# A change to a kernel

A Trainium2 kernel in raw Bass. Each change is traced through the code before it is run; then its result is given, and at the end why.

## The inputs

From the reference program:

~~~python
kernel_name = 'mk_flamingo_gated_d1_seqx_r4_4ac406'
~~~

The reference program's inputs, by name, type and shape:

~~~text
x: float32 [128, 128, 256]
ctx_1024: float32 [128, 128, 256]
fside_Bx16xSxS2_0: float32 [128, 16, 128, 128]
g_xattn: float32 [1]
g_ffn: float32 [1]
L0_xattn_Wq: float32 [256, 256]
L0_xattn_bq: float32 [256]
L0_xattn_Aq: float32 [8, 256]
L0_xattn_Bq: float32 [256, 8]
L0_xattn_Wk: float32 [256, 256]
L0_xattn_bk: float32 [256]
L0_xattn_Ak: float32 [8, 256]
L0_xattn_Bk: float32 [256, 8]
L0_xattn_Wv: float32 [256, 256]
L0_xattn_bv: float32 [256]
L0_xattn_Av: float32 [8, 256]
L0_xattn_Bv: float32 [256, 8]
L0_ffn_Wg: float32 [256, 8]
L0_ffn_bg: float32 [8]
L0_ffn_W1: float32 [8, 256, 256]
L0_ffn_b1: float32 [8, 256]
L0_ffn_W2: float32 [8, 256, 256]
L0_ffn_b2: float32 [8, 256]
~~~

## The kernel

This version passes the check below. Parts that the changes do not touch are left out, as marked.

~~~python
from contextlib import ExitStack
import concourse.bass as bass
from concourse import mybir
F32 = mybir.dt.float32
I32 = mybir.dt.int32
BF16 = mybir.dt.bfloat16
ALU = mybir.AluOpType
ACT = mybir.ActivationFunctionType
AX = mybir.AxisListType
P = 128
N = 128
HID = 256
KC = HID // P
HEADS = 16
# ... lines 15 to 19 left out
TOKENS = N * P
U = 8
FT = 256
HALVES = FT // P
# ... lines 24 to 26 left out
LIST = EXPERTS * TOKENS + TILES * FT
PAIRS = [(0, 0), (0, 1), (0, 2), (1, 0), (1, 1), (2, 0)]
ROWS = D * len(PAIRS)
CELL = 32
# ... lines 31 to 35 left out
class At:
    def __init__(self, i, k, width):
        self.i, self.k, self.width = i, k, width
    def slot(self, m):
        return self.k % m
    def n(self, mul=1, add=0):
        v = self.k * mul + add
        return self.i * (self.width * mul) + v
    def per(self, m, mul=1, add=0):
        v = (self.k // m) * mul + add
        return self.i * (self.width // m * mul) + v
    def minus(self, lag):
        return At(self.i, self.k - lag, self.width)
    def reached(self, least):
        return not isinstance(self.i, int) or self.i * self.width + self.k >= least
# ... lines 51 to 59 left out
def flamingo_block(nc, x, ctx_in, bias, g_xattn, g_ffn, wqT, bq, aq, bqT, wkT, bk, ak, bkT, wvT, bv, av, bvT,
                   wg, bg, w1, w2, b2, consts, row_consts, ids_const, out):
    ctx = ExitStack()
    with ctx:
        def sb(name, shape, dt=F32):
            return ctx.enter_context(nc.sbuf_tensor(name, shape, dt))
        def sem(name):
            return ctx.enter_context(nc.semaphore(name))
        x2_dram = nc.dram_tensor("x2_dram", (TOKENS, HID), F32, kind="Internal").ap()
        list_dram = nc.dram_tensor("list_dram", (LIST, 1), I32, kind="Internal").ap()
# ... lines 70 to 76 stand in the diff
        iota = cst[:, C_IOTA:C_IOTA + 32].rearrange("p (j e) -> p j e", e=EXPERTS)
        ebase = cst[:, C_BASE:C_BASE + 32].rearrange("p (j e) -> p j e", e=EXPERTS)
        W = {w: sb(f"w{w}", [P, KC, HID]) for w in "qkv"}
        A = {w: sb(f"a{w}", [RANK, HID]) for w in "qkv"}
        B = {w: sb(f"b{w}", [RANK, HID]) for w in "qkv"}
        bq_col = sb("bq_col", [P, KC])
        bk_col = sb("bk_col", [P, KC])
        bv_row = sb("bv_row", [1, HID])
# ... lines 85 to 88 left out
        x_sb = sb("x_sb", [P, 8, HID])
        ctx_sb = sb("ctx_sb", [P, 4, HID])
        sc = sb("sc", [P, 4, HEADS * P])
        xn = sb("xn", [P, 2, HID])
        XT = sb("XT", [P, 2, 2 * KC, 2 * P])
        F = {w: sb(f"f{w}", [P, KC * 2 * P]) for w in "qk"}
        REST = {w: sb(f"rest{w}", [P, KC * 2 * P]) for w in "qk"}
        PART = {w: sb(f"part{w}", [P, 3, KC * 2 * P], BF16) for w in "qk"}
        ST = {w: sb(f"st{w}", [ROWS, 2, HEADS, 2 * P], BF16) for w in "qk"}
        V = sb("V", [P, 8, HEADS, CELL])
        PT = sb("PT", [P, 2, HEADS * P])
        OT = sb("OT", [P, HEADS // 4 * P])
        negmax = sb("negmax", [P, 2, HEADS])
        rden = sb("rden", [P, HEADS])
        x2 = sb("x2", [P, 2, HID])
        xn2 = sb("xn2", [P, 2, HID])
        x2T = sb("x2T", [P, 2, KC, P])
        st, mv = sb("st", [P, 2, 6]), sb("mv", [P, 2, 2])
        ve, rs = sb("ve", [P, 2, 1]), sb("rs", [P, 2, 1])
        L = sb("L", [P, 4, EXPERTS])
        lmax, key, pick = sb("lmax", [P, 4]), sb("key", [P, 4, EXPERTS]), sb("pick", [P, 4])
        OH = sb("OH", [P, 4, EXPERTS])
# ... lines 111 to 117 stand in the diff
        zero8 = sb("zero8", [1, EXPERTS])
        end = sb("end", [1, EXPERTS])
        past = sb("past", [1, TILES, EXPERTS])
        ptn = sb("ptn", [1, TILES, EXPERTS])
        e_f, s_f, b_f, ec_f = (sb(t, [1, TILES]) for t in ("e_f", "s_f", "b_f", "ec_f"))
        tile_e = sb("tile_e", [1, TILES], I32)
        tile_b = sb("tile_b", [1, TILES], I32)
        ids = sb("ids", [P, 8, HALVES], I32)
        idc = sb("idc", [P, 4, HALVES], I32)
        old_sc = sc[:].rearrange("p s c -> p (s c)")
        xg = old_sc[:, 0:8 * FT * KC].rearrange("p (s a h) -> p s a h", s=8, a=HALVES)
        w2_sb = old_sc[:, 8 * FT * KC:12 * FT * KC].rearrange("p (s w) -> p s w", s=4)
        xgn = sb("xgn", [P, 2, HALVES, HID])
        xgT = sb("xgT", [P, 2, KC, FT])
        hT = sb("hT", [P, 2, KC, FT])
        w1_sb = sb("w1_sb", [P, 4, KC * HID + KC])
        b2_sb = sb("b2_sb", [1, 4, HID])
        stg, mvg = sb("stg", [P, HALVES, 6]), sb("mvg", [P, HALVES, 2])
        veg, rsg = sb("veg", [P, HALVES]), sb("rsg", [P, HALVES])
        og = sb("og", [P, 2, HALVES, HID])
        bank = [ctx.enter_context(nc.psum_tensor(f"bank{i}", [P, 512], F32)) for i in range(8)]
        b_s, b_t = bank[0:2], bank[2:4]
        b_o, b_x, b_vk, b_q = bank[4], bank[5], bank[6], bank[7]
# ... lines 141 to 143 left out
        s_set = sem("s_set")
        s_list0 = sem("s_list0")
        s_setp, s_setd, s_seta, s_setg = sem("s_setp"), sem("s_setd"), sem("s_seta"), sem("s_setg")
        x_in = [sem(f"x_in{i}") for i in range(8)]
        ctx_inn = [sem(f"ctx_in{i}") for i in range(4)]
        bias_in = [sem(f"bias_in{i}") for i in range(4)]
        st_ok, mv_ok = [sem(f"st_ok{i}") for i in range(2)], [sem(f"mv_ok{i}") for i in range(2)]
        ve_ok, rs_ok, xn_ok, xn2_ok = (sem(t) for t in ("ve_ok", "rs_ok", "xn_ok", "xn2_ok"))
        xt_ready, xt_evac = sem("xt_ready"), sem("xt_evac")
        v_ready, v_evac = sem("v_ready"), sem("v_evac")
        q_ready, q_evac, k_ready, k_evac = sem("q_ready"), sem("q_evac"), sem("k_ready"), sem("k_evac")
        p0_ok, p1_ok, rest_ok, p2_ok = sem("p0_ok"), sem("p1_ok"), sem("rest_ok"), sem("p2_ok")
        qk_in = [sem(f"qk_in{i}") for i in range(2)]
        s_ready, s_used, max_ok, sub_ok = sem("s_ready"), sem("s_used"), sem("max_ok"), sem("sub_ok")
        tr_ready, pt_ready = sem("tr_ready"), sem("pt_ready")
        o_ready, o_used = sem("o_ready"), sem("o_used")
        ot_ready, ot_evac = sem("ot_ready"), sem("ot_evac")
        rden_ok, x2_ok = sem("rden_ok"), sem("x2_ok")
        x2_out = [sem(f"x2_out{i}") for i in range(2)]
        x2t_ready, x2t_evac = sem("x2t_ready"), sem("x2t_evac")
# ... lines 164 to 171 stand in the diff
        w2_in = [sem(f"w2_in{i}") for i in range(4)]
        idc_ok = sem("idc_ok")
        xg_in = [sem(f"xg_in{i}") for i in range(8)]
        stg_ok, mvg_ok, veg_ok, rsg_ok, xgn_ok = (sem(t) for t in ("stg_ok", "mvg_ok", "veg_ok", "rsg_ok", "xgn_ok"))
        gt_ready, gt_evac, h_ready, h_ok, y_ready, og_ok = (
            sem(t) for t in ("gt_ready", "gt_evac", "h_ready", "h_ok", "y_ready", "og_ok"))
        og_out = [sem(f"og_out{i}") for i in range(2)]
        SETUP_DMAS = 20
        x_seq = x.rearrange("(a n) s h -> n s (a h)", a=1)
        ctx_seq = ctx_in.rearrange("(a n) s h -> n s (a h)", a=1)
# ... lines 182 to 189 stand in the diff
        def seq(i, k, lag):
            t = At(i, k - lag, U)
            if isinstance(i, int) and not 0 <= i * U + k - lag < N:
                return None
            return t
        def tile(i, k, lag):
            t = At(i, k - lag, FU)
            if isinstance(i, int) and not 0 <= i * FU + k - lag < TILES:
                return None
            return t
        def norms_at(i, k):
            which = [n for n, lag in enumerate((-5, 2)) if seq(i, k, lag)]
            return (which[0], which[-1] + 1) if which else None
        @block.sync
        def _(sp):
            def load(dst, src):
                sp.dma_start(dst, src).then_inc(s_set, 16)
            load(cst[:], consts)
            load(row[:], row_consts)
            load(ids4[:], ids_const)
# ... lines 210 to 221 left out
            sp.wait_ge(s_setg, 1)
            sp.dma_start(list_dram.rearrange("(p c) o -> p (c o)", p=P), empty[:]).then_inc(s_list0, 16)
            def step(i, k):
                t = seq(i, k, -6)
                if t:
                    if t.reached(4):
                        sp.wait_ge(xt_ready, t.n(1, -3))
                        sp.nop(nofuse=True)
                    sp.dma_start(ctx_sb[:, t.slot(4), :], ctx_seq[t.n()]).then_inc(ctx_inn[t.slot(4)], 16)
                    if t.reached(8):
                        sp.wait_ge(x2_ok, t.n(1, -7))
                        sp.nop(nofuse=True)
                        sp.wait_ge(xn_ok, t.n(1, -7))
                        sp.nop(nofuse=True)
                    sp.dma_start(x_sb[:, t.slot(8), :], x_seq[t.n()]).then_inc(x_in[t.slot(8)], 16)
                t = seq(i, k, -2)
                if t and t.slot(2) == 0:
                    pair = t.k // 2 % 2
                    sp.wait_ge(p2_ok, t.per(2, 2, 2))
                    sp.nop(nofuse=True)
                    if t.reached(4):
                        sp.wait_ge(s_ready, t.n(4, -8))
                    sp.nop(nofuse=True)
                    for w, which in (("q", 0), ("k", 1)):
                        for r, parts in enumerate(PAIRS):
                            sp.dma_start(ST[w][D * r:D * r + D, pair].rearrange("d (h c) t -> d h (c t)", c=KC),
                                         PART[w][:, parts[which], :]).then_inc(qk_in[pair], 16)
                t = seq(i, k, 2)
                if t:
                    sp.wait_ge(x2_ok, t.n(1, 1))
                    sp.nop(nofuse=True)
                    sp.dma_start(x2_seq[t.n()], x2[:, t.slot(2), :]).then_inc(x2_out[t.slot(2)], 16)
                t = seq(i, k, -3)
                if t:
                    if t.reached(4):
                        sp.wait_ge(tr_ready, t.n(4, -12))
                        sp.nop(nofuse=True)
                    for h in range(0, HEADS, 8):
# ... lines 260 to 268 stand in the diff
                if t:
                    if t.reached(8):
                        sp.wait_ge(og_out[t.slot(2)], t.per(2, 16 * HALVES, -48 * HALVES))
                        sp.nop(nofuse=True)
                    b = sp.value_load(tile_b[0:1, bass.ds(t.n(), 1)], min_val=0, max_val=LIST - FT)
                    sp.dma_start(ids[:, t.slot(8), :],
                                 list_dram[bass.ds(b, FT), :].rearrange("(p a) o -> p (a o)", p=P)
                                 ).then_inc(ids_in[t.slot(8)], 16)
                t = tile(i, k, -2)
                if t:
                    if t.reached(4):
                        sp.wait_ge(y_ready, t.n(1, -3))
                        sp.nop(nofuse=True)
                    e = sp.value_load(tile_e[0:1, bass.ds(t.n(), 1)], min_val=0, max_val=EXPERTS - 1)
                    sp.dma_start(w1_sb[:, t.slot(4)], w1[e]).then_inc(w1_in[t.slot(4)], 16)
                    sp.dma_start(w2_sb[:, t.slot(4)], w2[e]).then_inc(w2_in[t.slot(4)], 16)
                    sp.dma_start(b2_sb[:, t.slot(4)], b2[bass.ds(e, 1), :]).then_inc(w2_in[t.slot(4)], 16)
            run_steps(sp, FFIRST, FLAST, FU, FLOOP, fstep)
            for q in og_out:
                sp.wait_ge(q, 16 * HALVES * TILES // 2)
        @block.gpsimd
        def _(pool):
            nc.gpsimd.memset(empty[:], NO_TOKEN).then_inc(s_setg, 1)
            nc.gpsimd.memset(V[:], 1.0).then_inc(s_setg, 1)
            pool.wait_ge(s_setd, 9)
            pool.wait_ge(s_list0, 16)
            def subtract_max(t, h):
                pool.wait_ge(max_ok, t.n(2, h + 1))
# ... lines 297 to 334 stand in the diff
            def fstep(i, k):
                t = tile(i, k, -3)
                if t:
                    pool.wait_ge(idc_ok, t.n(1, 1))
                    if t.reached(8):
                        pool.wait_ge(og_ok, t.n(1, -7))
                    pool.nop(nofuse=True)
                    for a in range(HALVES):
                        nc.gpsimd.indirect_dma_start(
# ... lines 344 to 354 stand in the diff
                    pool.nop(nofuse=True)
                    for a in range(HALVES):
                        nc.gpsimd.indirect_dma_start(
# ... lines 358 to 363 stand in the diff
            mm = nc.tensor.matmul
            pe.wait_ge(s_set, 16 * SETUP_DMAS)
            for n, w in enumerate("qkv"):
                for c in range(KC):
                    ins = mm(bank[n][:, c * HID:(c + 1) * HID], A[w][:, c * P:(c + 1) * P], B[w][:],
                             start=True, stop=True)
            ins.then_inc(s_setp, 1)
            pe.wait_ge(s_setd, 9)
            def scores(t, q):
                pair, tok = t.k // 2 % 2, P * t.slot(2)
                if q == 0 and t.slot(2) == 0:
                    pe.wait_ge(qk_in[pair], t.per(4, 32 * len(PAIRS), 32 * len(PAIRS)))
                if q >= 2 or t.reached(1):
                    pe.wait_ge(s_used, t.n(4, q - 1))
                for h in range(4 * q, 4 * q + 4):
                    col = h % 8 * KC + h // 8
                    ins = mm(b_s[q % 2][:, P * (h % 4):P * (h % 4) + P], ST["q"][:, pair, col, tok:tok + P],
                             ST["k"][:, pair, col, tok:tok + P], start=True, stop=True)
                ins.then_inc(s_ready, 1)
            def turn(t, q):
                if q % 2 == 0:
                    pe.wait_ge(sub_ok, t.n(2, q // 2 + 1))
                if q >= 2 or t.reached(1):
                    pe.wait_ge(pt_ready, t.n(4, q - 1))
                for h in range(4):
                    o = 512 * q + P * h
# ... lines 390 to 396 stand in the diff
                if prev:
                    turn(prev, 0)
                if fin:
                    pe.wait_ge(pt_ready, fin.n(4, 4))
                    if fin.reached(1):
                        pe.wait_ge(ot_evac, fin.n())
                    pe.wait_ge(xt_evac, nxt.n() if nxt else N)
                    for h in range(HEADS):
                        j = h % 4
                        ins = mm(b_x[CELL * j:CELL * j + CELL, P * (h // 4):P * (h // 4) + P],
# ... lines 407 to 418 stand in the diff
                    for g in range(HEADS // 4):
                        ins = nc.tensor.transpose(b_o[:, P * g:P * g + P], OT[:, P * g:P * g + P], ident)
                if gate:
                    pe.wait_ge(x2t_evac, gate.n(1, 1))
                    for c in range(KC):
                        ins = mm(log_ps, x2T[:, gate.slot(2), c, :], wg_sb[:, c, :],
                                 start=(c == 0), stop=(c == KC - 1))
                grp = seq(i, k, 5)
                if grp and grp.slot(4) == 3:
                    pe.wait_ge(cnt_ok, grp.per(4, 4, 4))
                    mm(pos_ps, tri, OH[:], start=True, stop=False)
                    ins = mm(pos_ps, ones, CNT[:, 0:4, :], start=False, stop=True)
                if ins:
                    ins.then_inc(o_ready, 1)
                if nxt:
                    pe.wait_ge(xn_ok, nxt.n(1, 1))
                    pe.wait_ge(ctx_inn[nxt.slot(4)], nxt.per(4, 16, 16))
                    if nxt.reached(1):
                        pe.wait_ge(xt_evac, nxt.n())
                    if fin:
                        pe.wait_ge(ot_evac, fin.n(1, 1))
                    for c in range(KC):
                        nc.tensor.transpose(b_x[:, c * P:c * P + P],
                                            xn[:, nxt.slot(2), c * P:c * P + P], ident)
                    for c in range(KC):
                        ins = nc.tensor.transpose(b_x[:, (KC + c) * P:(KC + c) * P + P],
                                                  ctx_sb[:, nxt.slot(4), c * P:c * P + P], ident)
                    ins.then_inc(xt_ready, 1)
                if cur:
# ... lines 448 to 462 stand in the diff
                    if nxt.reached(1):
                        pe.wait_ge(v_evac, nxt.n())
                    if nxt.reached(2):
                        pe.wait_ge(k_evac, nxt.per(2))
                    mm(b_vk[:, 0:HID], ones[0:1, :], bv_row[:], start=True, stop=False)
                    for c in range(KC):
                        ins = mm(b_vk[:, 0:HID], XT[:, pair, KC + c, tok:tok + P], W["v"][:, c, :],
                                 start=False, stop=(c == KC - 1))
                    ins.then_inc(v_ready, 1)
                if cur:
                    scores(cur, 3)
                if prev:
                    turn(prev, 3)
                if nxt and nxt.slot(2) == 1:
                    if nxt.reached(2):
                        pe.wait_ge(q_evac, nxt.per(2))
                    if old:
                        pe.wait_ge(x2t_evac, old.n(1, 1))
                    for o in range(KC):
                        for c in range(KC):
# ... lines 483 to 494 stand in the diff
            def fstep(i, k):
                t = tile(i, k, 0)
                if t:
                    pe.wait_ge(gt_evac, t.n(1, 1))
                    pe.wait_ge(w1_in[t.slot(4)], t.per(4, 16, 16))
                    if t.reached(2):
                        pe.wait_ge(h_ok, t.n(1, -1))
                    for o in range(KC):
                        for c in range(KC):
                            ins = mm(bank[2 + t.slot(2)][:, FT * o:FT * o + FT],
                                     w1_sb[:, t.slot(4), c * HID + o * P:c * HID + o * P + P],
                                     xgT[:, t.slot(2), c, :], start=(c == 0), stop=(c == KC - 1))
                    ins.then_inc(h_ready, 1)
                t = tile(i, k, 1)
                if t:
                    pe.wait_ge(h_ok, t.n(1, 1))
                    pe.wait_ge(w2_in[t.slot(4)], t.per(4, 32, 32))
                    if t.reached(2):
                        pe.wait_ge(og_ok, t.n(1, -1))
                    for a in range(HALVES):
                        y_half = bank[6 + t.slot(2)][:, HID * a:HID * a + HID]
                        mm(y_half, ones[0:1, :], b2_sb[:, t.slot(4), :], start=True, stop=False)
                        for c in range(KC):
                            ins = mm(y_half, hT[:, t.slot(2), c, a * P:a * P + P],
                                     w2_sb[:, t.slot(4), c * HID:c * HID + HID], start=False, stop=(c == KC - 1))
                    ins.then_inc(y_ready, 1)
                t = tile(i, k, -1)
                if t:
                    pe.wait_ge(xgn_ok, t.n(HALVES, HALVES))
                    if t.reached(2):
                        pe.wait_ge(gt_evac, t.n(1, -1))
                    for c in range(KC):
                        for a in range(HALVES):
                            o = c * FT + a * P
                            ins = nc.tensor.transpose(bank[t.slot(2)][:, o:o + P],
                                                      xgn[:, t.slot(2), a, c * P:c * P + P], ident)
                    ins.then_inc(gt_ready, 1)
            run_steps(pe, FFIRST, FLAST, FU, FLOOP, fstep)
        @block.scalar
        def _(act):
            act.wait_ge(s_set, 16 * SETUP_DMAS)
# ... lines 536 to 558 stand in the diff
                    if nxt.reached(4):
# ... lines 560 to 577 stand in the diff
                        act.wait_ge(ot_ready, nxt.n(1, -7))
# ... lines 579 to 600 stand in the diff
                if t:
                    act.wait_ge(h_ready, t.n(1, 1))
                    if t.reached(2):
                        act.wait_ge(y_ready, t.n(1, -1))
                    for o in range(KC):
                        ins = nc.scalar.activation(hT[:, t.slot(2), o, :],
                                                   bank[2 + t.slot(2)][:, FT * o:FT * o + FT], ACT.Gelu,
                                                   bias=w1_sb[:, t.slot(4), KC * HID + o:KC * HID + o + 1])
                    ins.then_inc(h_ok, 1)
                t = tile(i, k, -1)
                if t:
                    act.wait_ge(gt_ready, t.n(1, 1))
                    if t.reached(2):
                        act.wait_ge(h_ready, t.n(1, -1))
                    nc.scalar.copy(xgT[:, t.slot(2)], bank[t.slot(2)][:].rearrange("p (c t) -> p c t", t=FT)
# ... lines 616 to 618 left out
        def _(dve):
# ... lines 620 to 622 left out
            for n, w in enumerate("qkv"):
                nc.vector.scalar_tensor_tensor(out=W[w][:], in0=bank[n][:].rearrange("p (c h) -> p c h", c=KC),
                                               scalar=LORA, in1=W[w][:], op0=ALU.mult, op1=ALU.add).then_inc(s_setd, 1)
# ... lines 626 to 628 left out
            nc.vector.tensor_scalar(W["q"][:], W["q"][:], D ** -0.5, None, ALU.mult).then_inc(s_setd, 1)
            nc.vector.tensor_scalar(bq_col[:], bq_col[:], D ** -0.5, None, ALU.mult).then_inc(s_setd, 1)
            nc.vector.tensor_scalar(W["v"][:], W["v"][:], tg[:, 0:1], None, ALU.mult).then_inc(s_setd, 1)
            nc.vector.tensor_scalar(bv_row[:], bv_row[:], tg[0:1, 0:1], None, ALU.mult).then_inc(s_setd, 1)
            dve.wait_ge(s_setd, 9)
            def row_apply(src, dst, mv, rs, rs_s, done, at, free=None):
                dve.wait_ge(rs_s, at)
                if free:
                    dve.wait_ge(*free)
                nc.vector.tensor_scalar(dst, src, mv[:, 0:1], rs, ALU.subtract, ALU.mult).then_inc(done, 1)
            def add_bias(t, q):
                if q == 0:
                    dve.wait_ge(bias_in[t.slot(4)], t.per(4, 32, 32))
# ... lines 642 to 652 left out
            def step(i, k):
                cur, done, gate, ahead = seq(i, k, 0), seq(i, k, 2), seq(i, k, 4), seq(i, k, -5)
                here = At(i, k, U)
                if cur:
                    add_bias(cur, 0)
                    add_bias(cur, 1)
                    row_max(cur, 0)
                if here.reached(2) and (gate or done or seq(i, k, 5)):
                    dve.wait_ge(o_ready, here.n(1, -1))
                    if gate:
                        if gate.slot(4) == 0 and gate.reached(4):
                            dve.wait_ge(oh_ok, gate.per(4))
                        ins = nc.vector.tensor_tensor(L[:, gate.slot(4), :], log_ps, bg_all[:], ALU.add)
                        ins.then_inc(l_ok, 1)
                    grp = seq(i, k, 5)
                    if grp and grp.slot(4) == 3:
                        g = grp.per(4, 1, 1)
                        if grp.reached(7):
                            dve.wait_ge(ids4_next, grp.per(4))
                        ins = nc.vector.tensor_tensor(where[:], pos_ps, ebase, ALU.add)
                        ins.then_inc(pos_ok, 1)
                        dve.wait_ge(pos_ok, g)
                        nc.vector.tensor_tensor(where[:], where[:], OH[:], ALU.mult).then_inc(where_ok, 1)
# ... lines 676 to 685 stand in the diff
                        nc.vector.reciprocal(rden[:], o_ps[:, :, D]).then_inc(rden_ok, 1)
                        dve.wait_ge(rden_ok, done.n(1, 1))
                        if done.reached(2):
                            dve.wait_ge(x2_out[done.slot(2)], done.per(2, 16))
                        y = x2[:, done.slot(2), :]
                        nc.vector.tensor_tensor(y.rearrange("p (h d) -> p h d", d=D), o_ps[:, :, 0:D],
                                                rden[:].unsqueeze(2).broadcast_to([P, HEADS, D]),
                                                ALU.mult).then_inc(o_used, 1)
                        dve.wait_ge(o_used, here.n(1, -1))
                        nc.vector.tensor_tensor(y, y, x_sb[:, done.slot(8), :], ALU.add).then_inc(x2_ok, 1)
                    else:
                        if gate:
                            dve.wait_ge(l_ok, gate.n(1, 1))
                        dve.sem_inc(o_used, 1)
                norms = []
                if ahead:
                    norms.append((0, ahead, x_sb[:, ahead.slot(8), :]))
                    dve.wait_ge(x_in[ahead.slot(8)], ahead.per(8, 16, 16))
# ... lines 704 to 726 left out
                if gate and gate.slot(4) == 3:
                    g = gate.per(4, 1, 1)
                    dve.wait_ge(l_ok, gate.n(1, 1))
# ... lines 730 to 744 left out
                    for j in range(4):
                        nc.vector.tensor_tensor(CNT[:, j + 1, :], CNT[:, j, :], OH[:, j, :], ALU.add).then_inc(cnt_ok, 1)
                        dve.wait_ge(cnt_ok, gate.per(4, 4, j + 1))
            run_steps(dve, FIRST, LAST, U, LOOP, step)
            made = [0]
            def link(ins):
                made[0] += 1
                ins.then_inc(s_tab, 1)
                dve.wait_ge(s_tab, made[0])
            M = TOKENS // FT
            dve.wait_ge(c_ready, 1)
            link(nc.vector.tensor_copy(cnt[:], b_o[0:1, 0:EXPERTS]))
            link(nc.vector.tensor_tensor(over[:], cnt[:].unsqueeze(2).broadcast_to([1, EXPERTS, M]),
# ... lines 758 to 760 left out
            link(nc.vector.tensor_tensor(past[:], row[:, R_J:R_J256].rearrange("p (j e) -> p j e", e=EXPERTS),
                                         end[:].unsqueeze(1).broadcast_to([1, TILES, EXPERTS]), ALU.is_ge))
            link(nc.vector.tensor_tensor(ptn[:], past[:], nt[:].unsqueeze(1).broadcast_to([1, TILES, EXPERTS]),
# ... lines 764 to 766 left out
            link(nc.vector.scalar_tensor_tensor(out=b_f[:], in0=s_f[:], scalar=float(-FT), in1=row[:, R_J256:R_END],
                                                op0=ALU.mult, op1=ALU.add))
            link(nc.vector.scalar_tensor_tensor(out=b_f[:], in0=e_f[:], scalar=float(TOKENS), in1=b_f[:],
                                                op0=ALU.mult, op1=ALU.add))
            link(nc.vector.tensor_scalar(ec_f[:], e_f[:], float(EXPERTS - 1), None, ALU.min))
# ... lines 772 to 790 stand in the diff
                    if t.reached(2):
                        dve.wait_ge(og_out[t.slot(2)], t.per(2, 16 * HALVES))
                    nc.vector.scalar_tensor_tensor(out=og[:, t.slot(2)].rearrange("p a h -> p (a h)"),
# ... lines 794 to 799 stand in the diff
                    for a in range(HALVES):
                        nc.vector.bn_stats(stg[:, a, :], xg[:, t.slot(8), a, :]).then_inc(stg_ok, 1)
                    for a in range(HALVES):
                        dve.wait_ge(stg_ok, t.n(HALVES, a + 1))
                        dve.nop(nofuse=True)
# ... lines 805 to 810 stand in the diff
    import concourse.bacc as bacc
    from concourse.bass_utils import run_bass_kernel_spmd
    a = {k: np.ascontiguousarray(v) for k, v in inputs.items()}
    def chunks(m):
        return np.ascontiguousarray(m.reshape(KC, P, -1).transpose(1, 0, 2))
    arrays = {
        "x": a["x"], "ctx_in": a["ctx_1024"], "bias": a["fside_Bx16xSxS2_0"],
        "g_xattn": a["g_xattn"].reshape(1), "g_ffn": a["g_ffn"].reshape(1),
    }
    def heads_inside(m):
        return np.ascontiguousarray(m.reshape(-1, KC, 8, D).transpose(0, 1, 3, 2).reshape(-1, HID))
    for w in "qkv":
# ... lines 823 to 825 left out
        b = b.reshape(1, HID) if w == "v" else b
# ... lines 827 to 857 left out
~~~

## The check

Each version is built for the chip and then run in the instruction-level simulator with its race detector on. The run must end, and the outputs must be finite and agree with the reference within bounds. A version can fail by a data race, a semaphore race, a deadlock, NaN or inf, wrong values, a read of memory that it has not written, or a refusal by the build. The simulator fills memory that was never written with NaN and refuses most reads of bytes that still belong to an earlier tile.

## Change 1, to the kernel above

~~~diff
--- before.py
+++ after.py
@@ -70,7 +70,7 @@
         cst = sb("cst", [P, C_END])
         row = sb("row", [1, R_END])
         ids4 = sb("ids4", [P, 4])
-        ids4_i = sb("ids4_i", [P, 4], I32)
+        ids4_i = sb("ids4_i", [P, 2, 4], I32)
         empty = sb("empty", [P, LIST // P], I32)
         ident, tri, ones = cst[:, C_ID:C_ID + P], cst[:, C_TRI:C_TRI + P], cst[:, C_ONE:C_ONE + P]
         minus_half = cst[:, C_HALF:C_HALF + 1]
@@ -111,7 +111,7 @@
         CNT = sb("CNT", [P, 5, EXPERTS])
         where = sb("where", [P, 4, EXPERTS])
         slot_f = sb("slot_f", [P, 4])
-        slot_i = sb("slot_i", [P, 4], I32)
+        slot_i = sb("slot_i", [P, 2, 4], I32)
         cnt = sb("cnt", [1, EXPERTS])
         over = sb("over", [1, EXPERTS, TOKENS // FT])
         nt = sb("nt", [1, EXPERTS])
@@ -164,8 +164,8 @@
         l_ok, lmax_ok, lt_ok, key_ok, pick_ok, oh_ok, cnt0_ok, cnt_ok = (
             sem(t) for t in ("l_ok", "lmax_ok", "lt_ok", "key_ok", "pick_ok", "oh_ok", "cnt0_ok", "cnt_ok"))
         ids4_ok, ids4_next = sem("ids4_ok"), sem("ids4_next")
-        pos_ok, where_ok, slotf_ok, slot_ok, ids_out = (
-            sem(t) for t in ("pos_ok", "where_ok", "slotf_ok", "slot_ok", "ids_out"))
+        pos_ok, where_ok, slotf_ok, slot_ok = (sem(t) for t in ("pos_ok", "where_ok", "slotf_ok", "slot_ok"))
+        ids_out = [sem(f"ids_out{i}") for i in range(2)]
         c_ready, s_tab, tab_ok = sem("c_ready"), sem("s_tab"), sem("tab_ok")
         ids_in = [sem(f"ids_in{i}") for i in range(8)]
         w1_in = [sem(f"w1_in{i}") for i in range(4)]
@@ -182,8 +182,8 @@
         bias_seq = bias.rearrange("n h q k -> n q h k")
         x2_seq = x2_dram.rearrange("(n s) h -> n s h", s=P)
         out_rows = out.rearrange("n s h -> (n s) h")
-        LOOP = (1, N // U - 1)
-        FIRST, LAST = -6, N + 5
+        LOOP = (2, N // U - 1)
+        FIRST, LAST = -6, N + 8
         FLOOP = (1, TILES // FU - 1)
         FFIRST, FLAST = -5, TILES + 1
         block = ctx.enter_context(nc.Block())
@@ -260,9 +260,8 @@
                         sp.dma_start(sc[:, t.slot(4), h * P:(h + 8) * P].rearrange("p (h k) -> p h k", h=8),
                                      bias_seq[t.n(), :, h:h + 8, :]).then_inc(bias_in[t.slot(4)], 16)
             run_steps(sp, FIRST, LAST, U, LOOP, step)
-            for q in x2_out:
+            for q in x2_out + ids_out:
                 sp.wait_ge(q, 16 * (N // 2))
-            sp.wait_ge(ids_out, 16 * N)
             sp.wait_ge(tab_ok, 1)
             def fstep(i, k):
                 t = tile(i, k, -5)
@@ -297,38 +296,46 @@
                 s = sc[:, t.slot(4), 1024 * h:1024 * h + 1024].rearrange("p (h k) -> p h k", h=8)
                 m = negmax[:, t.slot(2), 8 * h:8 * h + 8].unsqueeze(2).broadcast_to([P, 8, P])
                 nc.gpsimd.tensor_tensor(s, s, m, ALU.add).then_inc(sub_ok, 1)
+            def rest(t, n):
+                w = "qk"[n]
+                pool.wait_ge(p0_ok, t.per(2, 2, n + 1))
+                if t.reached(2):
+                    pool.wait_ge(p2_ok, t.per(2, 2, n - 1))
+                nc.gpsimd.tensor_tensor(REST[w][:], F[w][:], PART[w][:, 0, :], ALU.subtract).then_inc(rest_ok, 1)
+            def last_part(t, n):
+                w = "qk"[n]
+                pool.wait_ge(p1_ok, t.per(2, 2, n + 1))
+                nc.gpsimd.tensor_tensor(PART[w][:, 2, :], REST[w][:], PART[w][:, 1, :],
+                                        ALU.subtract).then_inc(p2_ok, 1)
             def step(i, k):
                 cur, late = seq(i, k, 0), seq(i, k, -2)
-                if late and late.slot(2) == 0:
-                    for n, w in enumerate("qk"):
-                        pool.wait_ge(p0_ok, late.per(2, 2, n + 1))
-                        if late.reached(2):
-                            pool.wait_ge(p2_ok, late.per(2, 2))
-                        nc.gpsimd.tensor_tensor(REST[w][:], F[w][:], PART[w][:, 0, :],
-                                                ALU.subtract).then_inc(rest_ok, 1)
+                split = late and late.slot(2) == 0
+                if split:
+                    rest(late, 0)
                 if cur:
                     subtract_max(cur, 0)
+                if split:
+                    rest(late, 1)
                 norms = norms_at(i, k)
                 if norms:
                     a, b = norms
                     pool.wait_ge(ve_ok, At(i, k, U).n(1, 6))
                     nc.gpsimd.tensor_tensor(rs[:, a:b, 0], ve[:, a:b, 0], minus_half.broadcast_to([P, b - a]),
                                             ALU.pow).then_inc(rs_ok, 1)
-                if late and late.slot(2) == 0:
-                    for n, w in enumerate("qk"):
-                        pool.wait_ge(p1_ok, late.per(2, 2, n + 1))
-                        nc.gpsimd.tensor_tensor(PART[w][:, 2, :], REST[w][:], PART[w][:, 1, :],
-                                                ALU.subtract).then_inc(p2_ok, 1)
+                if split:
+                    last_part(late, 0)
                 if cur:
                     subtract_max(cur, 1)
-                t = seq(i, k, 6)
-                if t and t.slot(4) == 3:
+                if split:
+                    last_part(late, 1)
+                t = seq(i, k, 9)
+                if t:
                     pool.wait_ge(slot_ok, t.per(4, 1, 1))
                     pool.nop(nofuse=True)
-                    for j in range(4):
-                        nc.gpsimd.indirect_dma_start(
-                            list_dram, bass.IndirectOffsetOnAxis(ap=slot_i[:, j:j + 1], axis=0),
-                            ids4_i[:, j:j + 1], None).then_inc(ids_out, 16)
+                    g, j = t.k // 4 % 2, t.slot(4)
+                    nc.gpsimd.indirect_dma_start(
+                        list_dram, bass.IndirectOffsetOnAxis(ap=slot_i[:, g, j:j + 1], axis=0),
+                        ids4_i[:, g, j:j + 1], None).then_inc(ids_out[g], 16)
             run_steps(pool, FIRST, LAST, U, LOOP, step)
             for q in x2_out:
                 pool.wait_ge(q, 16 * (N // 2))
@@ -344,11 +351,6 @@
                             xg[:, t.slot(8), a, :], None, x2_dram,
                             bass.IndirectOffsetOnAxis(ap=idc[:, t.slot(4), a:a + 1], axis=0)
                         ).then_inc(xg_in[t.slot(8)], 16)
-                t = tile(i, k, -2)
-                if t:
-                    pool.wait_ge(veg_ok, t.n(1, 1))
-                    nc.gpsimd.tensor_tensor(rsg[:], veg[:], minus_half.broadcast_to([P, HALVES]),
-                                            ALU.pow).then_inc(rsg_ok, 1)
                 t = tile(i, k, 2)
                 if t:
                     pool.wait_ge(og_ok, t.n(1, 1))
@@ -358,6 +360,11 @@
                             out_rows, bass.IndirectOffsetOnAxis(ap=ids[:, t.slot(8), a:a + 1], axis=0),
                             og[:, t.slot(2), a, :], None, bounds_check=TOKENS - 1, oob_is_err=False
                         ).then_inc(og_out[t.slot(2)], 16)
+                t = tile(i, k, -2)
+                if t:
+                    pool.wait_ge(veg_ok, t.n(1, 1))
+                    nc.gpsimd.tensor_tensor(rsg[:], veg[:], minus_half.broadcast_to([P, HALVES]),
+                                            ALU.pow).then_inc(rsg_ok, 1)
             run_steps(pool, FFIRST, FLAST, FU, FLOOP, fstep)
         @block.tensor
         def _(pe):
@@ -390,7 +397,7 @@
                     ins = nc.tensor.transpose(b_t[q % 2][:, P * h:P * h + P], sc[:, t.slot(4), o:o + P], ident)
                 ins.then_inc(tr_ready, 1)
             def step(i, k):
-                nxt, cur, prev, fin, old, gate = (seq(i, k, lag) for lag in (-4, 0, 1, 2, 3, 4))
+                nxt, late, cur, prev, fin, old, gate = (seq(i, k, lag) for lag in (-4, -2, 0, 1, 2, 3, 4))
                 here = At(i, k, U)
                 if cur:
                     scores(cur, 0)
@@ -407,12 +414,29 @@
                                  V[:, fin.slot(8), h, :], PT[:, fin.slot(2), P * h:P * h + P],
                                  start=True, stop=True, tile_position=(0, CELL * j))
                     ins.then_inc(ot_ready, 1)
+                if late and late.slot(2) == 0:
+                    pair = late.k // 2 % 2
+                    pe.wait_ge(v_evac, late.n(1, 2))
+                    for o in range(KC):
+                        for c in range(KC):
+                            ins = mm(b_vk[:, 256 * o:256 * o + 256], W["k"][:, c, o * P:o * P + P],
+                                     XT[:, pair, KC + c, :], start=(c == 0), stop=(c == KC - 1))
+                    ins.then_inc(k_ready, 1)
                 if cur:
                     scores(cur, 1)
                 if prev:
                     turn(prev, 1)
+                if old:
+                    pe.wait_ge(xn2_ok, old.n(1, 1))
+                    if old.reached(1):
+                        pe.wait_ge(x2t_evac, old.n())
+                    pe.wait_ge(q_evac, nxt.per(2) if nxt else N // 2)
+                    for c in range(KC):
+                        ins = nc.tensor.transpose(b_q[:, c * P:c * P + P],
+                                                  xn2[:, old.slot(2), c * P:c * P + P], ident)
+                    ins.then_inc(x2t_ready, 1)
                 ins = None
-                if here.reached(3):
+                if here.reached(3) and (fin or gate or seq(i, k, 5)):
                     pe.wait_ge(o_used, here.n(1, -2))
                 if fin:
                     pe.wait_ge(ot_evac, fin.n(1, 1))
@@ -448,15 +472,6 @@
                     scores(cur, 2)
                 if prev:
                     turn(prev, 2)
-                if old:
-                    pe.wait_ge(xn2_ok, old.n(1, 1))
-                    if old.reached(1):
-                        pe.wait_ge(x2t_evac, old.n())
-                    pe.wait_ge(q_evac, nxt.per(2) if nxt else N // 2)
-                    for c in range(KC):
-                        ins = nc.tensor.transpose(b_q[:, c * P:c * P + P],
-                                                  xn2[:, old.slot(2), c * P:c * P + P], ident)
-                    ins.then_inc(x2t_ready, 1)
                 if nxt:
                     pair, tok = nxt.k // 2 % 2, P * nxt.slot(2)
                     pe.wait_ge(xt_evac, nxt.n(1, 1))
@@ -483,12 +498,6 @@
                             ins = mm(b_q[:, 256 * o:256 * o + 256], W["q"][:, c, o * P:o * P + P],
                                      XT[:, pair, c, :], start=(c == 0), stop=(c == KC - 1))
                     ins.then_inc(q_ready, 1)
-                    pe.wait_ge(v_evac, nxt.n(1, 1))
-                    for o in range(KC):
-                        for c in range(KC):
-                            ins = mm(b_vk[:, 256 * o:256 * o + 256], W["k"][:, c, o * P:o * P + P],
-                                     XT[:, pair, KC + c, :], start=(c == 0), stop=(c == KC - 1))
-                    ins.then_inc(k_ready, 1)
             run_steps(pe, FIRST, LAST, U, LOOP, step)
             pe.wait_ge(o_used, N + 3)
             mm(b_o[:, 0:EXPERTS], ones, CNT[:, 4, :], start=True, stop=True).then_inc(c_ready, 1)
@@ -536,23 +545,49 @@
             nc.scalar.activation(tg[:], g_raw[:], ACT.Tanh).then_inc(s_seta, 1)
             act.wait_ge(s_setd, 9)
             act.wait_ge(s_setg, 2)
+            def project(t, n):
+                w, ps, ready, evac, col = (("q", b_q, q_ready, q_evac, bq_col),
+                                           ("k", b_vk, k_ready, k_evac, bk_col))[n]
+                act.wait_ge(ready, t.per(2, 1, 1))
+                if t.reached(2):
+                    act.wait_ge(rest_ok, t.per(2, 2, n - 1))
+                    act.wait_ge(qk_in[(t.k // 2 + 1) % 2], t.minus(2).per(4, 32 * len(PAIRS), 32 * len(PAIRS)))
+                for o in range(KC):
+                    ins = nc.scalar.activation(F[w][:, 256 * o:256 * o + 256], ps[:, 256 * o:256 * o + 256],
+                                               ACT.Identity, bias=col[:, o:o + 1])
+                ins.then_inc(evac, 1)
+                act.wait_ge(evac, t.per(2, 1, 1))
+                nc.scalar.copy(PART[w][:, 0, :], F[w][:]).then_inc(p0_ok, 1)
+            def second_part(t, n):
+                w = "qk"[n]
+                act.wait_ge(rest_ok, t.per(2, 2, n + 1))
+                nc.scalar.copy(PART[w][:, 1, :], REST[w][:]).then_inc(p1_ok, 1)
+            def probs(t, q):
+                act.wait_ge(tr_ready, t.n(4, q + 1))
+                if q == 0 and t.reached(2):
+                    act.wait_ge(ot_ready, t.n(1, -1))
+                nc.scalar.activation(PT[:, t.slot(2), 512 * q:512 * q + 512], b_t[q % 2][:],
+                                     ACT.Exp).then_inc(pt_ready, 1)
             def step(i, k):
                 nxt, late, prev, fin, old = (seq(i, k, lag) for lag in (-4, -2, 1, 2, 3))
-                def probs(q):
-                    act.wait_ge(tr_ready, prev.n(4, q + 1))
-                    if q == 0 and prev.reached(2):
-                        act.wait_ge(ot_ready, prev.n(1, -1))
-                    nc.scalar.activation(PT[:, prev.slot(2), 512 * q:512 * q + 512], b_t[q % 2][:],
-                                         ACT.Exp).then_inc(pt_ready, 1)
+                split = late and late.slot(2) == 0
                 if prev:
-                    probs(0)
+                    probs(prev, 0)
                 if fin:
                     act.wait_ge(ot_ready, fin.n(1, 1))
                     if fin.reached(1):
                         act.wait_ge(o_ready, fin.n())
                     nc.scalar.copy(OT[:], b_x[:]).then_inc(ot_evac, 1)
+                if split:
+                    project(late, 1)
                 if prev:
-                    probs(1)
+                    probs(prev, 1)
+                if old:
+                    act.wait_ge(x2t_ready, old.n(1, 1))
+                    if old.reached(2):
+                        act.wait_ge(o_ready, old.n(1, 1))
+                    nc.scalar.copy(x2T[:, old.slot(2)], b_q[:, 0:HID].rearrange("p (c t) -> p c t", t=P)
+                                   ).then_inc(x2t_evac, 1)
                 if nxt:
                     pair, tok = nxt.k // 2 % 2, P * nxt.slot(2)
                     act.wait_ge(xt_ready, nxt.n(1, 1))
@@ -560,18 +595,12 @@
                         act.wait_ge(k_ready, nxt.per(2, 1, -1))
                     nc.scalar.copy(XT[:, pair, :, tok:tok + P],
                                    b_x[:].rearrange("p (c t) -> p c t", t=P)).then_inc(xt_evac, 1)
-                if late and late.slot(2) == 0:
-                    for n, w in enumerate("qk"):
-                        act.wait_ge(rest_ok, late.per(2, 2, n + 1))
-                        nc.scalar.copy(PART[w][:, 1, :], REST[w][:]).then_inc(p1_ok, 1)
+                if split:
+                    second_part(late, 0)
                 if prev:
-                    probs(2)
-                if old:
-                    act.wait_ge(x2t_ready, old.n(1, 1))
-                    if old.reached(2):
-                        act.wait_ge(o_ready, old.n(1, 1))
-                    nc.scalar.copy(x2T[:, old.slot(2)], b_q[:, 0:HID].rearrange("p (c t) -> p c t", t=P)
-                                   ).then_inc(x2t_evac, 1)
+                    probs(prev, 2)
+                if split:
+                    second_part(late, 1)
                 if nxt:
                     act.wait_ge(v_ready, nxt.n(1, 1))
                     if nxt.reached(8):
@@ -579,22 +608,9 @@
                     nc.scalar.copy(V[:, nxt.slot(8), :, 0:D],
                                    b_vk[:, 0:HID].rearrange("p (h d) -> p h d", d=D)).then_inc(v_evac, 1)
                 if prev:
-                    probs(3)
+                    probs(prev, 3)
                 if nxt and nxt.slot(2) == 1:
-                    for n, (w, ps, ready, evac, col) in enumerate((("q", b_q, q_ready, q_evac, bq_col),
-                                                                   ("k", b_vk, k_ready, k_evac, bk_col))):
-                        act.wait_ge(ready, nxt.per(2, 1, 1))
-                        if nxt.reached(2):
-                            act.wait_ge(rest_ok, nxt.per(2, 2))
-                            act.wait_ge(qk_in[(nxt.k // 2 + 1) % 2],
-                                        nxt.minus(2).per(4, 32 * len(PAIRS), 32 * len(PAIRS)))
-                        for o in range(KC):
-                            ins = nc.scalar.activation(F[w][:, 256 * o:256 * o + 256],
-                                                       ps[:, 256 * o:256 * o + 256],
-                                                       ACT.Identity, bias=col[:, o:o + 1])
-                        ins.then_inc(evac, 1)
-                        act.wait_ge(evac, nxt.per(2, 1, 1))
-                        nc.scalar.copy(PART[w][:, 0, :], F[w][:]).then_inc(p0_ok, 1)
+                    project(nxt.minus(1), 0)
             run_steps(act, FIRST, LAST, U, LOOP, step)
             def fstep(i, k):
                 t = tile(i, k, 0)
@@ -676,10 +692,10 @@
                         dve.wait_ge(where_ok, g)
                         nc.vector.tensor_reduce(slot_f[:], where[:], AX.X, ALU.add).then_inc(slotf_ok, 1)
                         dve.wait_ge(slotf_ok, g)
-                        if grp.reached(7):
-                            dve.wait_ge(ids_out, grp.per(4, 64))
-                        nc.vector.tensor_copy(ids4_i[:], ids4[:]).then_inc(ids4_ok, 1)
-                        nc.vector.tensor_copy(slot_i[:], slot_f[:]).then_inc(slot_ok, 1)
+                        if grp.reached(11):
+                            dve.wait_ge(ids_out[grp.k // 4 % 2], grp.per(8, 64))
+                        nc.vector.tensor_copy(ids4_i[:, grp.k // 4 % 2, :], ids4[:]).then_inc(ids4_ok, 1)
+                        nc.vector.tensor_copy(slot_i[:, grp.k // 4 % 2, :], slot_f[:]).then_inc(slot_ok, 1)
                         dve.wait_ge(ids4_ok, g)
                         nc.vector.tensor_scalar(ids4[:], ids4[:], float(4 * P), None, ALU.add).then_inc(ids4_next, 1)
                     if done:
@@ -772,19 +788,6 @@
             link(nc.vector.tensor_copy(tile_e[:], ec_f[:]))
             nc.vector.tensor_copy(tile_b[:], b_f[:]).then_inc(tab_ok, 1)
             def fstep(i, k):
-                t = tile(i, k, -4)
-                if t:
-                    dve.wait_ge(ids_in[t.slot(8)], t.per(8, 16, 16))
-                    if t.reached(4):
-                        dve.wait_ge(xg_in[(t.k + 4) % 8], t.minus(4).per(8, 32, 32))
-                    nc.vector.tensor_scalar(idc[:, t.slot(4), :], ids[:, t.slot(8), :], float(TOKENS - 1), None,
-                                            ALU.min).then_inc(idc_ok, 1)
-                t = tile(i, k, -1)
-                if t:
-                    for a in range(HALVES):
-                        row_apply(xg[:, t.slot(8), a, :], xgn[:, t.slot(2), a, :], mvg[:, a, :], rsg[:, a:a + 1],
-                                  rsg_ok, xgn_ok, t.n(1, 1),
-                                  (gt_ready, t.n(1, -1)) if a == 0 and t.reached(2) else None)
                 t = tile(i, k, 2)
                 if t:
                     dve.wait_ge(y_ready, t.n(1, 1))
@@ -794,6 +797,12 @@
                                                    in0=bank[6 + t.slot(2)][:], scalar=tg[:, 1:2],
                                                    in1=xg[:, t.slot(8)].rearrange("p a h -> p (a h)"),
                                                    op0=ALU.mult, op1=ALU.add).then_inc(og_ok, 1)
+                t = tile(i, k, -1)
+                if t:
+                    for a in range(HALVES):
+                        row_apply(xg[:, t.slot(8), a, :], xgn[:, t.slot(2), a, :], mvg[:, a, :], rsg[:, a:a + 1],
+                                  rsg_ok, xgn_ok, t.n(1, 1),
+                                  (gt_ready, t.n(1, -1)) if a == 0 and t.reached(2) else None)
                 t = tile(i, k, -2)
                 if t:
                     dve.wait_ge(xg_in[t.slot(8)], t.per(8, 32, 32))
@@ -805,6 +814,13 @@
                         nc.vector.bn_aggr(mvg[:, a, :], stg[:, a, :]).then_inc(mvg_ok, 1)
                     dve.wait_ge(mvg_ok, t.n(HALVES, HALVES))
                     nc.vector.tensor_scalar(veg[:], mvg[:, :, 1], EPS, None, ALU.add).then_inc(veg_ok, 1)
+                t = tile(i, k, -4)
+                if t:
+                    dve.wait_ge(ids_in[t.slot(8)], t.per(8, 16, 16))
+                    if t.reached(4):
+                        dve.wait_ge(xg_in[(t.k + 4) % 8], t.minus(4).per(8, 32, 32))
+                    nc.vector.tensor_scalar(idc[:, t.slot(4), :], ids[:, t.slot(8), :], float(TOKENS - 1), None,
+                                            ALU.min).then_inc(idc_ok, 1)
             run_steps(dve, FFIRST, FLAST, FU, FLOOP, fstep)
 def kernel(**inputs):
     import numpy as np
~~~

### Trace

1. The diff, in order.
   - `ids4_i` and `slot_i` become `[P, 2, 4]`, and `ids_out` becomes two semaphores.
   - `LOOP` starts at 2 and `LAST` is N + 8. SP's final waits cover both `ids_out`.
   - Pool: `rest` and `last_part` are interleaved with `subtract_max`. The list scatter goes to lag 9, one column a step.
   - Pool tail: `rsg` moves behind the output scatter.
   - PE: the K projection (`b_vk`) moves from the end of an odd step to the next even step. The x2T transposes (`b_q`) move earlier, and the `o_used` wait gains a guard.
   - ACT: `project`, `second_part` and `probs` are reordered.
   - DVE: slot writes use parity g, and tail blocks are reordered to lags 2, -1, -2, -4.

2. Range. The last scatter is t=127 at step 136 = N + 8, which is inside `LAST`. The first looped step is 16, where t = 16-9 = 7. There t.k=-9, slot(4)=3, -9//4=-3, parity 1 (group 1), and `per(4,1,1)` = 4-3+1 = 2, as group 1 needs. A loop from 1 would have reached t=-1; from 2 it does not. The last looped trip, i=14, ends at step 119, where lag -6 gives 125, a valid index.

3. Do steps 133 to 136 wait for a count that never comes? DVE increments `o_used` only under `gate or done or seq(i, k, 5)`, at steps 2..132, which gives 131 = N+3. PE's wait `here.n(1, -2)` would ask 132 at step 134, but the added guard removes it after step 132, where it asks 130. The final `pe.wait_ge(o_used, N + 3)` is met. `norms_at` returns None past step 129.

4. `o_ready`. The moved x2T code assigns `ins`, then `ins = None` follows it, so no stray increment attaches. Steps 2..132 each set `ins` through fin, gate or group.

5. Scatter buffers. DVE writes group g at step 4g+8; Pool reads it at 4g+9..4g+12 after `slot_ok` g+1. `ids4_i` is copied before `slot_i` on the same DVE queue. Reuse: grp=11 (g=2) waits `ids_out[0]` >= (11//8)*64 = 64, which is group 0's four DMAs of 16. grp=19 (g=4) waits 128, groups 0 and 2. In the loop, grp.k=-5 with i=2 gives parity 0 and 128-64 = 64. Could later DMAs fill the count? Group g+2's scatters need a `slot_ok` that comes after this wait, so only the intended increments can meet it. At the end each semaphore has 16 groups * 64 = 1024 = 16*(N//2), SP's wait. The operands are still `[P, 1]` slices.

6. K projection. At even step s, late=s+2, pair p=(s+2)/2. It waits `v_evac` s+4, i.e. V of sequence s+3, evacuated in ACT's step s-1. At s=-2 the wait is 2; at s=124 it is 128, the total. V of nxt=s+4 then waits `k_evac` (s+4)/2 = p+1, which includes this K, so `b_vk` is never overwritten early. ACT's `project(late, 1)` precedes its V evacuation and needs nothing from V, so no circle forms. The next K at s+2 follows the V waits, hence the K evacuation too.

7. XT reuse. ACT waits `k_ready` `nxt.per(2, 1, -1)`: pair p-2 finished. K still follows Q of the same pair on PE (Q at odd s-1, K at s), and the Trainium skill states that matmuls complete in program order, so the Q read is covered as well.

8. `project`. For q of pair p, `rest_ok` >= 2p-1 is REST q of p-1; for k it is 2p, REST k of p-1. Increments alternate q,k, so F is free. `qk_in[(p+1)%2]` with `minus(2).per(4,192,192)`: p=1 gives 192 on parity 0, p=2 192 on parity 1, p=3 384 on parity 0. Each pair makes 12 DMAs * 16 = 192, so the prior pair's reads of PART have ended. Next increments on that parity belong to pair p+1, whose `p2_ok` depends on ACT work after this wait.

9. REST. `rest(t, n)` waits `p2_ok` 2p-1 or 2p, and that `last_part` itself waited `p1_ok` of the same operand, so both readers of old REST are finished. `p0_ok` order is q at the end of step 2p-3, k in step 2p-2, matching n+1.

10. Is there a cycle in even step s? Pool `rest(late,1)` needs ACT's k project, which needs PE's K, which needs `turn(prev,0)`, `pt_ready` of fin and `v_evac`, all from step s-1 work. `scores(cur,1)` needs DVE's previous step. `subtract_max(cur,0)` needs scores 0 and 1, which follow K without needing REST. ACT `second_part(late,1)` needs only that Pool work. Pool's `rs` comes later; DVE waits for it, but `o_ready` of step s needs no DVE norm of step s. The DMAs ACT awaits are SP's of step s-2. No edge returns to a later point.

11. x2T. `xn2_ok` s-2 concerns sequence s-3, normalized at DVE step s-1. The DVE apply lines are left out; the lag 2 in `norms_at` places it there. `b_q` was last read by the q project: the wait is `q_evac` (s+4)//2, for even s the projection at the end of step s-1; from s=124 it is 64, reached at step 123. Q waits `x2t_evac` for this same x2T. ACT waits `o_ready` s-2, the gate read of the old x2T slot at step s-1.

12. Tail, DVE step s. og(s-2) needs `y_ready` s-1 from PE step s-1. The apply of s+1 needs `rsg_ok` s+2 from Pool step s-1. Stats of s+2 still follow the apply that reads `mvg`. idc(s+4) waits gathers of s, which Pool issued at step s-3. Pool step s gathers s+3 needing idc from DVE step s-1, scatters s-2 after DVE's first block, then takes `veg_ok` s+3. First trip: ids(0) at -5, idc(0) at -4, gather at -3, stats at -2, apply at -1. `rsg` is rewritten only after `veg_ok`, which follows the apply reading it. Reused `ids` slots still wait for `og_out`: t=8 asks 32, tile 0's two scatters.

13. Resources: 32 bytes a partition more and one semaphore more, around 117 by the printed list.

14. Weighing: every moved block took its wait with it, or has one with a matching count. The riskiest new access is the K projection into `b_vk` one step later, closed by `pe.wait_ge(v_evac, late.n(1, 2))` and the V block's `k_evac` wait. The double-buffered slots are closed by `grp.per(8, 64)`. The forecast is that the version passes.

Verdict before the run: it passes the check (chance of passing: 88 in 100).

### Result

The version passed the check.

## Why change 1 passed

A near version failed with a semaphore race:

~~~text
SemaphoreRace: DVE (I-8965) waits for semaphore $174 ids_out >= 64, which can be met by Pool (I-2122) (incremented it to 16), Pool (I-2143) (incremented it to 32), Pool (I-2154) (incremented it to 48), Pool (I-2175) (incremented it to 64) and also by Pool (I-2175) (incremented it to 64), Pool (I-2186) (incremented it to 80), Pool (I-2207) (incremented it to 96), Pool (I-2218) (incremented it to 112): on hardware the wait may pass after either.
~~~

From that version to this one (the hunks that bear on the fault; 2 others are left out):

~~~diff
--- before.py
+++ after.py
@@ -165,6 +165,6 @@
             sem(t) for t in ("l_ok", "lmax_ok", "lt_ok", "key_ok", "pick_ok", "oh_ok", "cnt0_ok", "cnt_ok"))
         ids4_ok, ids4_next = sem("ids4_ok"), sem("ids4_next")
-        pos_ok, where_ok, slotf_ok, slot_ok, ids_out = (
-            sem(t) for t in ("pos_ok", "where_ok", "slotf_ok", "slot_ok", "ids_out"))
+        pos_ok, where_ok, slotf_ok, slot_ok = (sem(t) for t in ("pos_ok", "where_ok", "slotf_ok", "slot_ok"))
+        ids_out = [sem(f"ids_out{i}") for i in range(2)]
         c_ready, s_tab, tab_ok = sem("c_ready"), sem("s_tab"), sem("tab_ok")
         ids_in = [sem(f"ids_in{i}") for i in range(8)]
@@ -261,7 +261,6 @@
                                      bias_seq[t.n(), :, h:h + 8, :]).then_inc(bias_in[t.slot(4)], 16)
             run_steps(sp, FIRST, LAST, U, LOOP, step)
-            for q in x2_out:
+            for q in x2_out + ids_out:
                 sp.wait_ge(q, 16 * (N // 2))
-            sp.wait_ge(ids_out, 16 * N)
             sp.wait_ge(tab_ok, 1)
             def fstep(i, k):
@@ -337,5 +336,5 @@
                     nc.gpsimd.indirect_dma_start(
                         list_dram, bass.IndirectOffsetOnAxis(ap=slot_i[:, g, j:j + 1], axis=0),
-                        ids4_i[:, g, j:j + 1], None).then_inc(ids_out, 16)
+                        ids4_i[:, g, j:j + 1], None).then_inc(ids_out[g], 16)
             run_steps(pool, FIRST, LAST, U, LOOP, step)
             for q in x2_out:
@@ -695,5 +694,5 @@
                         dve.wait_ge(slotf_ok, g)
                         if grp.reached(11):
-                            dve.wait_ge(ids_out, grp.per(4, 64, -64))
+                            dve.wait_ge(ids_out[grp.k // 4 % 2], grp.per(8, 64))
                         nc.vector.tensor_copy(ids4_i[:, grp.k // 4 % 2, :], ids4[:]).then_inc(ids4_ok, 1)
                         nc.vector.tensor_copy(slot_i[:, grp.k // 4 % 2, :], slot_f[:]).then_inc(slot_ok, 1)
~~~

The easiest place to break was the reuse of the two-deep `ids4_i` and `slot_i`. The scatters are now spread over `seq(i, k, 9)`, one column a step. When DVE rewrites parity 0 for grp = 11 (step 16), group 1's scatters, which began at step 13, may be in flight beside group 0's.

The near version counted all of them on one `ids_out` and waited `grp.per(4, 64, -64)` = 2*64-64 = 64. Its message prints seven Pool increments, up to 112, and says that I-2122 to I-2175 or I-2175 to I-2218 can meet that 64. The first three scatters might then still be unfinished when their source columns are overwritten.

Here each parity has its own semaphore. `dve.wait_ge(ids_out[grp.k // 4 % 2], grp.per(8, 64))` asks (11//8)*64 = 64 of `ids_out[0]`, exactly group 0's four DMAs. The next increments there are group 2's, whose `slot_ok` comes after this wait.

The deciding rule is the message's: different increments can meet one wait. The Trainium skill's DMA page gives the chip's side: DMAs in flight that share a semaphore can fill each other's count. Harm to the near version on a chip is likely, not run.

The kernel before the change also had one `ids_out`. There, `grp.per(4, 64)` was the total issued so far, and the next group's scatters waited for a later `slot_ok`.

The trace in hindsight. Step 5 decided it. It asked whether later DMAs could fill the count and closed that with group g+2's `slot_ok`; its 64, 128 and 1024 recount correctly. The near run confirms that this was a live danger.

Step 10 is false in "scores 0 and 1, which follow K": PE issues `scores(cur, 0)` first in the step, before the K projection, and only `scores(cur, 1)` follows it. The absence of a cycle still holds.

Step 11 placed the xn2 apply from the lag in `norms_at`, as those DVE lines are left out. The pass settles that doubt for the simulator, and the deadlock doubt of step 10 as well.

To carry over. When a group of DMAs is spread over steps so that two groups overlap, check whether a wait for the older group can be met by the younger group's increments on the same semaphore. If each buffer slot has its own semaphore, check that the slot's next DMA is issued after the wait, or after the DMAs that the wait counts have completed.
